# A change to a kernel

A Trainium2 kernel in raw Bass. Each change is traced through the code before it is run; then its result is given, and at the end why.

## The inputs

From the reference program:

~~~python
kernel_name = 'mk_seq_postln_d1_jaxref_r8_30e129'
~~~

The reference program's inputs, by name, type and shape:

~~~text
L0_attn_x: float32 [16, 512, 128]
L0_attn_w_qkv: float32 [128, 384]
L0_attn_b_qkv: float32 [384]
L0_attn_w_proj: float32 [128, 128]
L0_attn_b_proj: float32 [128]
L0_ffn_attn_nw: float32 [128]
L0_ffn_attn_nb: float32 [128]
L0_ffn_wg: float32 [128, 8]
L0_ffn_inter_w: float32 [8, 128, 512]
L0_ffn_inter_b: float32 [8, 512]
L0_ffn_output_w: float32 [8, 512, 128]
L0_ffn_output_b: float32 [8, 128]
L0_ffn_res_inter_w: float32 [128, 512]
L0_ffn_res_inter_b: float32 [512]
L0_ffn_res_output_w: float32 [512, 128]
L0_ffn_res_output_b: float32 [128]
L0_ffn_res_coef: float32 [128, 2]
~~~

## The kernel

This version passes the check below. Parts that the changes do not touch are left out, as marked.

~~~python
from contextlib import ExitStack
import concourse.bass as bass
from concourse import mybir
F32 = mybir.dt.float32
F32R = mybir.dt.float32r
BF16 = mybir.dt.bfloat16
U32 = mybir.dt.uint32
ALU = mybir.AluOpType
ACT = mybir.ActivationFunctionType
AX = mybir.AxisListType
P = 128
LN_EPS = 1e-5
GATE_LN_EPS = 1e-12
def build(nc, x_tok, x_T, w_attn, b_proj, small, inter_w, output_w, res_w, res_out_w, consts, out):
    NB, T, D = x_tok.shape
    J = T // P
    E, _, I = inter_w.shape
    IC = I // P
    S = NB * T
    CAP = max(4, -(-S // E))
    TPE = CAP // T
    NG = E + 2
    assert D == P and J == 4 and TPE == 2 and NB % 2 == 0
    slots_dram = nc.dram_tensor("slots_dram", [S, D], F32).ap()
    moe_dram = nc.dram_tensor("moe_dram", [S + 1, D], F32).ap()
    MS = 4
# ... lines 27 to 34 left out
    with ExitStack() as ctx:
        def sb(name, shape, dt=F32):
            return ctx.enter_context(nc.sbuf_tensor(name, shape, dt))
        def sem(name):
            return ctx.enter_context(nc.semaphore(name))
# ... lines 40 to 71 left out
        psum = [ctx.enter_context(nc.psum_tensor(f"bank{i}", [P, 512], F32)) for i in range(8)]
# ... lines 73 to 88 left out
        NT = E * TPE
# ... lines 90 to 104 left out
        back2_done = sem("back2_done")
        def wait(eng, s, n):
            if not isinstance(n, int) or n > 0:
                eng.wait_ge(s, n)
        EARLY = 2
        assert NB > 4 + EARLY
        def res_high(act, b, u):
            wait(act, in2_done, IC * (b - 1))
            act.activation(xH[:, u:u + 1], kept[:, bass.ds(b, 1), 1], ACT.Copy).then_inc(xH_ready, 1)
        def res_low(ve, b, u):
            ve.wait_ge(xH_ready, b + 1)
            wait(ve, in2_done, IC * (b - 1))
            ve.tensor_tensor(xL[:, u:u + 1], kept[:, bass.ds(b, 1), 1], xH[:, u:u + 1].bitcast(F32),
                             ALU.subtract).then_inc(xL_ready, 1)
        def res_up(pe, b, u, c):
            if c == 0:
                pe.wait_ge(xL_ready, b + 1)
            wait(pe, h2_ready, IC * (b - 1) + c + 1)
            q = slice(c * P, (c + 1) * P)
            pe.matmul(psum[c][:], resH[:, q], xH[:, u], start=True, stop=False)
            pe.matmul(psum[c][:], resL[:, q], xH[:, u], start=False, stop=False)
            pe.matmul(psum[c][:], resH[:, q], xL[:, u], start=False, stop=True).then_inc(in2_done, 1)
        def res_gelu(act, b, u, c):
            act.wait_ge(in2_done, IC * b + c + 1)
            wait(act, out2_done, b - 1)
            act.activation(h2[:, u, c], psum[c][:], ACT.Gelu_apprx_tanh, bias=res_bias[:, c:c + 1])\
                .then_inc(h2_ready, 1)
        def res_down(pe, b, u, c):
            if c == 0:
                wait(pe, rT_ready, b - 1)
            pe.wait_ge(h2_ready, IC * b + c + 1)
            mm = pe.matmul(psum[4 + 3 * u][:], res_out[:, c], h2[:, u, c], start=(c == 0), stop=(c == IC - 1))
            if c == IC - 1:
                mm.then_inc(out2_done, 1)
        def res_outT(act, b, u):
            act.wait_ge(out2_done, b + 1)
            wait(act, back2_done, b - 1)
            act.activation(rT[:, u], psum[4 + 3 * u][:], ACT.Identity, bias=res_obcol).then_inc(rT_ready, 1)
# ... lines 143 to 147 left out
        def load_tile(sp, t, u):
            wait(sp, sT_done, t - 1)
            sp.dma_start(s_in[:, u].rearrange("p j d -> p (j d)"), slots_t[:, bass.ds(t, 1)])\
                .then_inc(s_loaded[u], 16)
# ... lines 152 to 159 left out
        with ExitStack() as c1:
            def sb1(name, shape, dt=F32):
                return c1.enter_context(nc.sbuf_tensor(name, shape, dt))
            def sem1(name):
                return c1.enter_context(nc.semaphore(name))
# ... lines 165 to 235 left out
            xnT_ready = sem1("xnT_ready")
            xn_kept = [sem(f"xn_kept{i}") for i in range(2)]
            logit_done = sem1("logit_done")
            gate_step = sem1("gate_step")
# ... lines 240 to 243 left out
            GS = 12
            SS = 5
            W_DMAS = 3
            LAST = 3
            def real(b):
                return not isinstance(b, int) or 0 <= b < NB
            def schedule(eng, step):
                for i in range(5):
                    step(i, i % 2)
                with eng.Fori(0, (NB - 8) // 2) as n:
                    step(n * 2 + 5, 1)
                    step(n * 2 + 6, 0)
                for i in range(NB - 3, NB + LAST):
                    step(i, i % 2)
            with nc.Block() as block:
                @block.sync
                def _(sp):
                    def load_xt(b, u):
                        wait(sp, xtL_ready, b - 1)
                        sp.dma_start(xt_in[:, u], x_T[:, bass.ds(b * T, T)]).then_inc(xt_loaded[u], 16)
                    def load_x(b, u):
                        wait(sp, xb_ready, b - 1)
                        wait(sp, pv_done, b - 1)
                        sp.dma_start(x_in[:, u].rearrange("p j d -> p (j d)"),
                                     x_tok.rearrange("b (p j) d -> p b (j d)", j=J)[:, bass.ds(b, 1)])\
                            .then_inc(x_loaded[u], 16)
                    sp.dma_start(w_raw[:].rearrange("p n d -> p (n d)"), w_attn).then_inc(w_loaded, 16)
                    load_xt(0, 0)
                    load_xt(1, 1)
                    load_x(0, 0)
                    sp.dma_start(res_raw[:], res_w).then_inc(res_w_loaded, 16)
                    load_xt(2, 0)
                    slots_z = slots_dram.rearrange("(q p m r) d -> q p m (r d)", q=4, p=P, r=I // D)
                    def step(i, u):
                        v = 1 - u
                        if real(i + 3):
                            load_xt(i + 3, v)
                        if real(i + 1):
                            load_x(i + 1, v)
                        if real(i - 2):
                            sp.wait_ge(xnT_ready, i - 1)
                            sp.dma_start(kept[:, bass.ds(i - 2, 1)], xn_both[:, u]).then_inc(xn_kept[u], 16)
                        if isinstance(i, int) and i < 2:
                            sp.wait_ge(zero_set, 1)
                            for q in (2 * i, 2 * i + 1):
                                sp.dma_start(slots_z[q], zero_t[:].rearrange("p (a n) -> p a n", a=1)
                                             .broadcast_to([P, S // (4 * P * (I // D)), I])).then_inc(zeroed, 16)
                            if i == 1:
                                sp.dma_start(moe_dram[S:S + 1, :], zero_t[0:1, 0:D]).then_inc(zeroed, 16)
                    schedule(sp, step)
                    load_weights(sp, 0, 0)
                    load_weights(sp, 1, 1)
                    for k in range(2):
                        sp.wait_ge(xn_kept[k], 16 * NB // 2)
                    for k in range(2):
                        sp.wait_ge(scattered[k], 16 * J * NB // 2)
                    load_tile(sp, 0, 0)
                    load_tile(sp, 1, 1)
                @block.tensor
                def _(pe):
# ... lines 304 to 329 left out
                    def rank(b, u):
                        pe.wait_ge(mask_ready, b + 1)
                        pe.wait_ge(gate_step, GS * b + 1)
                        R = psum[7][:, 0:J * E].rearrange("p (j e) -> p j e", j=J)
# ... lines 334 to 379 left out
                    def step(i, u):
                        v = 1 - u
                        if real(i):
                            scores(i, u)
                        if real(i - 1):
                            values(i - 1, v, range(J - 1))
                        if real(i - 3):
                            rank(i - 3, v)
                        if real(i - 1):
                            values(i - 1, v, (J - 1,))
                        if isinstance(i, int) and i == NB + 1:
                            pe.wait_ge(res_loaded, 16)
                            pe.wait_ge(probT_ready, J * NB)
                            for c in range(IC):
                                res_down(pe, 0, 0, c)
                        if real(i + 1):
                            project(i + 1, v)
                        if real(i - 2):
                            turn_xn(i - 2, u)
                        if isinstance(i, int) and i == NB + 1:
                            res_up(pe, 1, 1, 0)
                        if real(i - 1):
                            out_proj(i - 1, v)
                        if real(i):
                            turn_probs(i, u, (0, 1))
                        if real(i - 2):
                            logits(i - 2, u)
                        if real(i):
                            turn_probs(i, u, (2, 3))
                        if isinstance(i, int) and i == NB:
                            pe.wait_ge(prob_ready, J * NB)
                            for c in range(IC):
                                res_up(pe, 0, 0, c)
                        if isinstance(i, int) and i == NB + 1:
                            for c in range(1, IC - 1):
                                res_up(pe, 1, 1, c)
                    schedule(pe, step)
                    res_up(pe, 1, 1, IC - 1)
                    pe.wait_ge(slot_step, SS * (NB - 1) + 1)
                    for c in range(IC):
                        res_down(pe, 1, 1, c)
                @block.scalar
                def _(act):
                    act.dma_start(vecs[:], small).then_inc(w_loaded, 16)
                    act.dma_start(bproj_row[:], b_proj.rearrange("(a d) -> a d", a=1)).then_inc(w_loaded, 16)
                    act.dma_start(cst[:], consts).then_inc(consts_loaded, 16)
                    act.dma_start(res_out[:], res_out_w.rearrange("(c p) d -> p c d", p=P)).then_inc(res_loaded, 16)
                    def x_high(b, u):
                        act.wait_ge(xt_loaded[u], (b // 2 + 1) * 16)
                        wait(act, scores_done, J * (b - 1))
                        act.activation(xtH[:, u], xt_in[:, u], ACT.Copy).then_inc(xtH_ready, 1)
                    def z_high(b, u):
                        act.wait_ge(z_done, b + 1)
                        wait(act, scores_done, J * (b - 1))
                        act.activation(zH[:, u], psum[0][:], ACT.Identity, bias=c_z[:]).then_inc(zH_ready, 1)
                    def exps(b, u):
                        for j in range(J):
                            act.wait_ge(max_ready, J * b + j + 1)
                            wait(act, t_done, J * (b - 1) + j + 1)
                            if j == 0:
                                wait(act, rinv_ready, b - 1)
                            act.activation(prob[:, j], psum[j][:], ACT.Exp, bias=nmax[:, u, j:j + 1],
                                           accum_out=rsum[:, u, j:j + 1]).then_inc(prob_ready, 1)
                    def normalise(b, u):
                        act.wait_ge(nb_ready, b + 1)
                        wait(act, xnT_done, b - 1)
                        wait(act, xn_kept[u], (b // 2) * 16)
                        wait(act, scattered[u], (b // 2) * 16 * J)
                        for j in range(J):
                            act.activation(xn[:, u, j], r1[:, u, j], ACT.Identity, bias=nb[:, u, j:j + 1],
                                           scale=rs[:, u, 0, j:j + 1]).then_inc(xn_ready, 1)
                    def gate_exp(b, u):
                        act.wait_ge(gate_step, GS * b + 4)
                        wait(act, gate_step, GS * (b - 1))
                        act.activation(gex[:, u], lgd[:], ACT.Exp).then_inc(gex_ready, 1)
                    def o_copy(b, u):
                        act.wait_ge(pv_done, b + 1)
                        wait(act, proj_done, b)
                        act.activation(oT[:], psum[6][:], ACT.Copy).then_inc(oT_ready, 1)
# ... lines 459 to 462 left out
                    def probT_copy(b, u, j):
                        act.wait_ge(t_done, J * b + j + 1)
                        wait(act, pv_done, b - 1)
                        act.activation(probT[:, u, :, j * P:(j + 1) * P],
                                       psum[4 + j % 2][:].rearrange("p (k q) -> p k q", k=J), ACT.Copy)\
                            .then_inc(probT_ready, 1)
                    x_high(0, 0)
                    act.wait_ge(prep, 6)
                    z_high(0, 0)
                    x_high(1, 1)
                    def step(i, u):
                        v = 1 - u
                        if real(i):
                            exps(i, u)
                        if isinstance(i, int) and i == NB + 1:
                            normalise(i - 2, u)
                        if real(i - 3):
                            gate_exp(i - 3, v)
                        if real(i - 2) and not (isinstance(i, int) and i == NB + 1):
                            normalise(i - 2, u)
                        if real(i + 2):
                            x_high(i + 2, u)
                        if real(i - 1):
                            o_copy(i - 1, v)
                        if real(i + 1):
                            z_high(i + 1, v)
                        if real(i - 2):
                            xnT_copy(i - 2, u)
                        if real(i):
                            for j in range(J):
                                probT_copy(i, u, j)
                        if isinstance(i, int) and NB - 1 <= i < NB - 1 + EARLY:
                            act.wait_ge(xn_kept[i - (NB - 1)], 16)
                            res_high(act, i - (NB - 1), i - (NB - 1))
                        if isinstance(i, int) and i == NB:
                            for c in range(IC):
                                res_gelu(act, 0, 0, c)
                        if isinstance(i, int) and i == NB + 1:
                            res_outT(act, 0, 0)
                    schedule(act, step)
                    for c in range(IC):
                        res_gelu(act, 1, 1, c)
                    res_outT(act, 1, 1)
                @block.vector
                def _(ve):
                    ve.memset(ones_b[:], 1.0).then_inc(prep, 1)
                    ve.memset(ones_row[:], 1.0).then_inc(prep, 1)
                    ve.wait_ge(prep_mm, 1)
                    scale = float(D) ** -0.5
                    ve.tensor_scalar(a_f[:], psum[0][:, 0:D], scale, None, ALU.mult).then_inc(prep, 1)
                    ve.wait_ge(prep, 3)
                    ve.tensor_copy(aH[:], a_f[:]).then_inc(prep, 1)
                    ve.wait_ge(prep, 4)
                    ve.tensor_tensor(aL[:], a_f[:], aH[:].bitcast(F32), ALU.subtract).then_inc(prep, 1)
                    ve.wait_ge(prep_mm, 4)
                    ve.tensor_scalar(c_z[:], psum[1][:, 0:1], scale, None, ALU.mult).then_inc(prep, 1)
                    ve.tensor_copy(w_vp[:], psum[2][:, 0:D]).then_inc(prep, 1)
                    ve.tensor_copy(b_vp[:], psum[3][:, 0:D]).then_inc(prep, 1)
                    ve.wait_ge(consts_loaded, 16)
                    ve.tensor_copy(ident_b[:], ident).then_inc(prep, 1)
                    ve.tensor_copy(upper_b[:], cst[:, P:2 * P]).then_inc(prep, 1)
                    ve.memset(tsum[:, 0], 0.0).then_inc(prep_w, 1)
                    ve.wait_ge(prep_w, 1)
                    ve.wait_ge(prep, 6)
                    def z_low(b, u):
                        ve.wait_ge(zH_ready, b + 1)
                        wait(ve, scores_done, J * (b - 1))
                        ve.scalar_tensor_tensor(zL[:, u], psum[0][:], c_z[:], zH[:, u].bitcast(F32),
                                                ALU.add, ALU.subtract).then_inc(zL_ready, 1)
                    def row_max(b, u, j):
                        ve.wait_ge(scores_done, J * b + j + 1)
# ... lines 534 to 541 left out
                    def slots_and_coefs(b, u):
                        s0, g0 = SS * b, GS * b
                        R = psum[7][:, 0:J * E].rearrange("p (j e) -> p j e", j=J)
# ... lines 545 to 569 left out
                    def slot_coef(b, u):
                        ve.wait_ge(gate_step, GS * (b + 1))
                        ve.scalar_tensor_tensor(coefs(b, 2), loc[:], float(CAP), cg[:, u], ALU.is_lt, ALU.mult)\
                            .then_inc(slot_step, 1)
# ... lines 574 to 577 left out
                    def x_norm(b, u):
                        ve.wait_ge(rinv_ready, b + 1)
                        ve.wait_ge(proj_done, b + 1)
                        ve.wait_ge(xb_ready, b + 1)
                        wait(ve, xn_ready, J * (b - 1))
                        for j in range(J):
                            ve.scalar_tensor_tensor(r1[:, u, j], psum[6][:, j * D:(j + 1) * D], rinv[:, j:j + 1],
                                                    xb[:, u, j], ALU.mult, ALU.add).then_inc(r1_ready, 1)
                        wait(ve, mom_step, MS * b)
                        for j in range(J):
                            ve.wait_ge(r1_ready, J * b + j + 1)
                            ve.bn_stats(stats[:, j], r1[:, u, j]).then_inc(stats_ready, 1)
                        ve.wait_ge(stats_ready, J * (b + 1))
                        wait(ve, nb_ready, b)
                        moments(ve, stats, mom, var, mom_step, MS * b)
                        ve.wait_ge(mom_step, MS * b + MS)
                        wait(ve, s_ready, b - 1)
                        ve.tensor_scalar(vq[:, u, 0:2],
                                         var[:].rearrange("p (a j) -> p a j", a=1).broadcast_to([P, 2, J]),
                                         1.0 + GATE_LN_EPS, GATE_LN_EPS * LN_EPS, ALU.mult, ALU.add)\
                            .then_inc(vq_ready, 1)
                        ve.tensor_scalar(vq[:, u, 2], var[:], LN_EPS, None, ALU.add).then_inc(vq_ready, 1)
                    def coefs(b, n):
                        return coef_all[:, bass.ds(b, 1), :, n]
                    def spread(t, n):
                        return t.rearrange("p (j a) -> p j a", a=1).broadcast_to([P, J, n])
                    def gate(b, u):
                        g0 = GS * b
                        def after(n):
                            ve.wait_ge(gate_step, g0 + n)
                        L = psum[7][:, 0:J * NG].rearrange("p (j e) -> p j e", j=J)
# ... lines 609 to 631 left out
                        ve.tensor_tensor(tsum[:, 1 - u], tsum[:, u], maskb[:, u], ALU.add).then_inc(gate_step, 1)
                    z_low(0, 0)
                    ve.wait_ge(res_w_loaded, 16)
                    ve.tensor_copy(resH[:], res_raw[:]).then_inc(prep_w, 1)
                    ve.wait_ge(prep_w, 2)
                    ve.tensor_tensor(resL[:], res_raw[:], resH[:].bitcast(F32), ALU.subtract).then_inc(prep_w, 1)
                    def step(i, u):
                        v = 1 - u
                        if real(i):
                            row_max(i, u, 0)
                            row_max(i, u, 1)
                        if real(i - 2):
                            norm_bias(i - 2, u)
                        if real(i):
                            row_max(i, u, 2)
                            row_max(i, u, 3)
                        if real(i - 3):
                            gate(i - 3, v)
                            slots_and_coefs(i - 3, v)
                        if real(i - 1):
                            row_sums(i - 1, v)
                        if real(i + 1):
                            z_low(i + 1, v)
                        if real(i - 3):
                            slot_coef(i - 3, v)
                        if real(i - 1):
                            x_norm(i - 1, v)
                        if isinstance(i, int) and NB - 1 <= i < NB - 1 + EARLY:
                            ve.wait_ge(xn_kept[i - (NB - 1)], 16)
                            res_low(ve, i - (NB - 1), i - (NB - 1))
                    schedule(ve, step)
                    ve.wait_ge(slot_step, SS * NB)
                    ve.wait_ge(gate_step, GS * NB)
                @block.gpsimd
                def _(po):
                    po.memset(zero_t[:], 0.0).then_inc(zero_set, 1)
                    po.memset(expo[:, 0:J], -0.5).then_inc(prep_g, 1)
                    po.memset(expo[:, J:2 * J], 0.5).then_inc(prep_g, 1)
                    po.memset(expo[:, 2 * J:3 * J], -0.5).then_inc(prep_g, 1)
                    po.memset(coef_mul[:], 1.0).then_inc(prep_g, 1)
                    po.wait_ge(prep_g, 4)
                    po.memset(coef_mul[:, :, 3], 2.0).then_inc(prep_g, 1)
                    po.wait_ge(w_loaded, 16 * W_DMAS)
                    po.tensor_copy(bv_b[:], b_v.broadcast_to([P, P])).then_inc(prep_g, 1)
                    po.wait_ge(prep_g, 6)
                    def x_low(b, u):
                        po.wait_ge(xtH_ready, b + 1)
                        wait(po, scores_done, J * (b - 1))
                        po.tensor_tensor(xtL[:, u], xt_in[:, u], xtH[:, u].bitcast(F32), ALU.subtract)\
                            .then_inc(xtL_ready, 1)
                    def x_bias(b, u):
                        po.wait_ge(x_loaded[u], (b // 2 + 1) * 16)
                        wait(po, r1_ready, J * (b - 1))
                        po.tensor_tensor(xb[:, u], x_in[:, u],
                                         b_vp[:].rearrange("p (a d) -> p a d", a=1).broadcast_to([P, J, D]),
                                         ALU.add).then_inc(xb_ready, 1)
                    def factors(b, u):
                        po.wait_ge(vq_ready, 2 * b + 2)
                        wait(po, xn_ready, J * (b - 1))
                        po.tensor_tensor(rs[:, u, 0], vq[:, u, 0], expo[:, 0:J], ALU.pow).then_inc(rs_ready, 1)
                        wait(po, s_ready, b - 1)
                        po.tensor_tensor(rs[:, u, 1:3], vq[:, u, 1:3],
                                         expo[:, J:3 * J].rearrange("p (a j) -> p a j", a=2), ALU.pow)\
                            .then_inc(rs_ready, 1)
                        po.wait_ge(rs_ready, 2 * b + 2)
                        po.tensor_tensor(coef_all[:, bass.ds(b, 1), :, 3], rs[:, u, 1], rs[:, u, 2], ALU.mult)\
                            .then_inc(s_ready, 1)
                    x_low(0, 0)
                    x_low(1, 1)
                    po.wait_ge(prep, 8)
                    def step(i, u):
                        v = 1 - u
                        if real(i - 2):
                            factors(i - 2, u)
                        if real(i):
                            x_bias(i, u)
                        if real(i + 2):
                            x_low(i + 2, u)
                        if real(i - 3):
                            if isinstance(i, int) and i == 3:
                                po.wait_ge(zeroed, 80)
                            scatter(po, i - 3, v)
                    schedule(po, step)
                    po.wait_ge(s_ready, NB)
                    po.wait_ge(slot_kept, NB)
        with ExitStack() as c2:
            def sb2(name, shape, dt=F32):
                return c2.enter_context(nc.sbuf_tensor(name, shape, dt))
            def sem2(name):
                return c2.enter_context(nc.semaphore(name))
# ... lines 722 to 750 left out
            def real(t):
                return not isinstance(t, int) or 0 <= t < NT
            def more(e):
                return not isinstance(e, int) or e < E
            def schedule(eng, step):
                for t in range(4):
                    step(t, t // 2, t)
                with eng.Fori(0, (NT - 8) // 4) as n:
                    for k in range(4):
                        step(n * 4 + (4 + k), n * 2 + (2 + k // 2), k)
                for t in range(NT - 4, NT + 2):
                    step(t, t // 2, t % 4)
            with nc.Block() as block:
                @block.sync
                def _(sp):
                    def store(t, u):
                        sp.wait_ge(e_ready, t + 1)
                        sp.dma_start(moe_t[:, bass.ds(t, 1)], e_out[:, u].rearrange("p j d -> p (j d)"))\
                            .then_inc(e_stored[u], 16)
                    def step(t, e, k):
                        if real(t + 2):
                            load_tile(sp, t + 2, k % 2)
                        if k % 2 == 1 and more(e + 2):
                            load_weights(sp, e + 2, k // 2)
                        if real(t - 2):
                            store(t - 2, k % 2)
                    schedule(sp, step)
                @block.tensor
                def _(pe):
                    def turn(t, k):
                        pe.wait_ge(s_loaded[k % 2], (t // 2 + 1) * 16)
                        wait(pe, sT_ready, t)
                        for j in range(J):
                            mm = pe.transpose(psum[6][:, j * P:(j + 1) * P], s_in[:, k % 2, j], ident)
                        mm.then_inc(sT_done, 1)
                    def up(t, e, k, c):
                        w = k // 2
                        if c == 0:
                            pe.wait_ge(sL_ready, t + 1)
                            pe.wait_ge(wiL_ready, e + 1)
                        wait(pe, h_ready, IC * (t - 1) + c + 1)
                        q = slice(c * P, (c + 1) * P)
                        pe.matmul(psum[c][:], wiH[:, w, q], sH[:, k % 2], start=True, stop=False)
                        pe.matmul(psum[c][:], wiL[:, w, q], sH[:, k % 2], start=False, stop=False)
                        pe.matmul(psum[c][:], wiH[:, w, q], sL[:, k % 2], start=False, stop=True).then_inc(in_done, 1)
                    def down(t, e, k, c):
                        w = k // 2
                        if c == 0:
                            pe.wait_ge(woL_ready, e + 1)
                            wait(pe, eT_ready, t)
                        pe.wait_ge(hL_ready, IC * t + c + 1)
                        pe.matmul(psum[4][:], woH[:, w, c], hH[:, k % 2, c], start=(c == 0), stop=False)
                        pe.matmul(psum[4][:], woL[:, w, c], hH[:, k % 2, c], start=False, stop=False)
                        pe.matmul(psum[4][:], woH[:, w, c], hL[:, k % 2, c], start=False, stop=(c == IC - 1))\
                            .then_inc(down_done, 1)
                    def back(t):
                        pe.wait_ge(eT_ready, t + 1)
                        wait(pe, e_ready, t)
                        for j in range(J):
                            mm = pe.transpose(psum[5][:, j * P:(j + 1) * P], eT[:, j * P:(j + 1) * P], ident)
                        mm.then_inc(back_done, 1)
                    turn(0, 0)
                    def step(t, e, k):
                        if real(t + 1):
                            turn(t + 1, (k + 1) % 4)
                        for c in range(IC):
                            if real(t):
                                up(t, e, k, c)
                            if isinstance(t, int) and t == NT:
                                pe.wait_ge(h_ready, IC * (NT - 1) + c + 1)
                                res_up(pe, EARLY, EARLY % 2, c)
                            if real(t - 1):
                                down(t - 1, e if k % 2 else e - 1, (k - 1) % 4, c)
                            if c == 1 and real(t - 2):
                                back(t - 2)
                    schedule(pe, step)
                @block.scalar
                def _(act):
                    def s_norm(t, u):
                        act.wait_ge(sT_done, t + 1)
                        wait(act, sL_ready, t)
                        act.activation(s_f[:], psum[6][:], ACT.Identity, bias=ln_b, scale=ln_w).then_inc(sT_ready, 1)
                    def gelu(t, e, k, c):
                        act.wait_ge(in_done, IC * t + c + 1)
                        if c == 0:
                            act.wait_ge(hb_ready, e + 1)
                        wait(act, hL_ready, IC * (t - 1) + c + 1)
                        act.activation(h[:, c], psum[c][:], ACT.Gelu_apprx_tanh,
                                       bias=hb[:, k // 2, c:c + 1]).then_inc(h_ready, 1)
                    def e_bias(t, w):
                        act.wait_ge(down_done, IC * (t + 1))
                        wait(act, back_done, t)
                        act.activation(eT[:], psum[4][:], ACT.Identity, bias=ob[:, w:w + 1]).then_inc(eT_ready, 1)
                    def e_copy(t, u):
                        act.wait_ge(back_done, t + 1)
                        wait(act, e_stored[u], (t // 2) * 16)
                        act.activation(e_out[:, u].rearrange("p j d -> p (j d)"), psum[5][:], ACT.Copy)\
                            .then_inc(e_ready, 1)
                    s_norm(0, 0)
                    def step(t, e, k):
                        if real(t + 1):
                            s_norm(t + 1, 1 - k % 2)
                        if isinstance(t, int) and t == NT - 1:
                            res_high(act, EARLY, EARLY % 2)
                        if real(t):
                            gelu(t, e, k, 0)
                            gelu(t, e, k, 1)
                        if isinstance(t, int) and t == NT:
                            for c in range(2):
                                res_gelu(act, EARLY, EARLY % 2, c)
                        if real(t - 2):
                            e_copy(t - 2, k % 2)
                        if real(t):
                            gelu(t, e, k, 2)
                            gelu(t, e, k, 3)
                        if isinstance(t, int) and t == NT:
                            res_high(act, EARLY + 1, (EARLY + 1) % 2)
                            for c in range(2, IC):
                                res_gelu(act, EARLY, EARLY % 2, c)
                        if real(t - 1):
                            e_bias(t - 1, (k - 1) % 4 // 2)
                    schedule(act, step)
                @block.gpsimd
                def _(po):
                    def split_out(e, w):
                        po.wait_ge(wo_loaded[w], (e // 2 + 1) * 16)
                        wait(po, down_done, IC * TPE * (e - 1))
                        po.tensor_tensor(woH[:, w], wo_in[:, w], zero_t[:, 0:I].rearrange("p (c d) -> p c d", c=IC), ALU.add).then_inc(woH_ready, 1)
                        po.wait_ge(woH_ready, e + 1)
                        po.tensor_tensor(woL[:, w], wo_in[:, w], woH[:, w].bitcast(F32), ALU.subtract)\
                            .then_inc(woL_ready, 1)
                    split_out(0, 0)
                    split_out(1, 1)
                    with po.Fori(0, (E - 2) // 2) as n:
                        split_out(n * 2 + 2, 0)
                        split_out(n * 2 + 3, 1)
                @block.vector
                def _(ve):
                    def prepare(e, w):
                        ve.wait_ge(wi_loaded[w], (e // 2 + 1) * 16)
                        wait(ve, in_done, IC * TPE * (e - 1))
                        ve.tensor_copy(wiH[:, w], wi_in[:, w]).then_inc(wiH_ready, 1)
                        ve.wait_ge(wiH_ready, e + 1)
                        ve.tensor_tensor(wiL[:, w], wi_in[:, w], wiH[:, w].bitcast(F32), ALU.subtract)\
                            .then_inc(wiL_ready, 1)
                        wait(ve, h_ready, IC * TPE * (e - 1))
                        ve.tensor_copy(hb[:, w:w + 1], e_bcol[:, bass.ds(e, 1)]).then_inc(hb_ready, 1)
                        wait(ve, eT_ready, TPE * (e - 1))
                        ve.tensor_copy(ob[:, w:w + 1], e_obcol[:, bass.ds(e, 1)]).then_inc(ob_ready, 1)
                    def s_split(t, u):
                        ve.wait_ge(sT_ready, t + 1)
                        wait(ve, in_done, IC * (t - 1))
                        ve.tensor_copy(sH[:, u], s_f[:]).then_inc(sH_ready, 1)
                        ve.wait_ge(sH_ready, t + 1)
                        ve.tensor_tensor(sL[:, u], s_f[:], sH[:, u].bitcast(F32), ALU.subtract).then_inc(sL_ready, 1)
                    def h_split(t, u, c):
                        ve.wait_ge(h_ready, IC * t + c + 1)
                        wait(ve, down_done, IC * (t - 2) + c + 1)
                        ve.tensor_copy(hH[:, u, c], h[:, c]).then_inc(hH_ready, 1)
                        ve.wait_ge(hH_ready, IC * t + c + 1)
                        ve.tensor_tensor(hL[:, u, c], h[:, c], hH[:, u, c].bitcast(F32), ALU.subtract)\
                            .then_inc(hL_ready, 1)
                    prepare(0, 0)
                    s_split(0, 0)
                    def step(t, e, k):
                        if real(t + 1):
                            s_split(t + 1, 1 - k % 2)
                        if isinstance(t, int) and NT - 1 <= t <= NT:
                            res_low(ve, EARLY + t - (NT - 1), (EARLY + t - (NT - 1)) % 2)
                        if real(t):
                            for c in range(IC):
                                h_split(t, k % 2, c)
                                if c == 1 and k % 2 == 0 and more(e + 1):
                                    prepare(e + 1, 1 - k // 2)
                    schedule(ve, step)
                    ve.wait_ge(ob_ready, E)
        with ExitStack() as c3:
            def sb3(name, shape, dt=F32):
                return c3.enter_context(nc.sbuf_tensor(name, shape, dt))
            def sem3(name):
                return c3.enter_context(nc.semaphore(name))
            idx = sb3("idx", [P, 2, J], U32)
            gcoef = sb3("gcoef", [P, 2, J])
            coef = sb3("coef", [P, 2, J, 4])
            moe = sb3("moe", [P, 2, J, D])
            y0 = sb3("y0", [P, 2, J, D])
            y1 = sb3("y1", [P, J, D])
            y2 = sb3("y2", [P, 2, J, D])
            st2 = sb3("st2", [P, J, 6])
            mom2 = sb3("mom2", [P, J, 3])
            mean2 = sb3("mean2", [P, 2, J])
            var2 = sb3("var2", [P, J])
            ve2 = sb3("ve2", [P, 2, J])
            rs2 = sb3("rs2", [P, 2, J])
            res = sb3("res", [P, 2, J, D])
            idx_ready = sem3("idx_ready")
            gcoef_ready = sem3("gcoef_ready")
            coef_ready = sem3("coef_ready")
            gathered = [sem3(f"gathered{i}") for i in range(2)]
            y0_ready = sem3("y0_ready")
            y1_ready = sem3("y1_ready")
            y2_ready = sem3("y2_ready")
            st2_ready = sem3("st2_ready")
            mom2_step = sem3("mom2_step")
            mean2_ready = sem3("mean2_ready")
            ve2_ready = sem3("ve2_ready")
            rs2_ready = sem3("rs2_ready")
            res_ready = sem3("res_ready")
            stored = [sem3(f"stored{i}") for i in range(2)]
            out_v = out.rearrange("b (p j) d -> p b (j d)", j=J)
            def real(b):
                return not isinstance(b, int) or 0 <= b < NB
            def late(b, first=EARLY):
                return not isinstance(b, int) or first <= b < NB
            def schedule(eng, step):
                for b in range(EARLY, 4):
                    step(b, b % 2)
                with eng.Fori(0, (NB - 6) // 2) as n:
                    step(n * 2 + 4, 0)
                    step(n * 2 + 5, 1)
                for b in range(NB - 2, NB + 3):
                    step(b, b % 2)
            with nc.Block() as block:
                @block.tensor
                def _(pe):
                    def back(b, u):
                        pe.wait_ge(rT_ready, b + 1)
                        wait(pe, y1_ready, J * (b - 1))
                        for j in range(J):
                            mm = pe.transpose(psum[5 + u][:, j * P:(j + 1) * P], rT[:, u, j * P:(j + 1) * P], ident)
                        mm.then_inc(back2_done, 1)
                    def step(b, u):
                        for c in range(IC):
                            if late(b, EARLY + 1):
                                res_up(pe, b, u, c)
                            if late(b - 1):
                                res_down(pe, b - 1, 1 - u, c)
                            if c == 1 and real(b - 2):
                                back(b - 2, u)
                    schedule(pe, step)
                @block.scalar
                def _(act):
                    def weigh(b, u):
                        act.wait_ge(gcoef_ready, b + 1)
                        act.wait_ge(gathered[u], (b // 2 + 1) * 16 * J)
                        wait(act, y1_ready, J * (b - 1))
                        for j in range(J):
                            act.activation(y0[:, u, j], moe[:, u, j], ACT.Copy, scale=gcoef[:, u, j:j + 1])\
                                .then_inc(y0_ready, 1)
                    def step(b, u):
                        for c in range(IC):
                            if late(b, EARLY + 1):
                                res_gelu(act, b, u, c)
                        if isinstance(b, int) and b == EARLY + 1:
                            weigh(0, 0)
                        if late(b - 1):
                            res_outT(act, b - 1, 1 - u)
                        if late(b + 2):
                            res_high(act, b + 2, u)
                        if real(b - 2) and not (isinstance(b, int) and b == EARLY):
                            weigh(b - 2, u)
                    schedule(act, step)
                @block.gpsimd
                def _(po):
                    def index(b, u):
                        wait(po, gathered[u], (b // 2) * 16 * J)
                        po.tensor_copy(idx[:, u:u + 1], slot_all[:, bass.ds(b, 1)]).then_inc(idx_ready, 1)
                    def gcoefs(b, u):
                        po.tensor_tensor(gcoef[:, u:u + 1], coef_all[:, bass.ds(b, 1), :, 2],
                                         coef_mul[:, :, 0].rearrange("p (a j) -> p a j", a=1), ALU.mult)\
                            .then_inc(gcoef_ready, 1)
                    def coefs(b, u):
                        wait(po, y2_ready, J * (b - 1))
                        po.tensor_tensor(coef[:, u:u + 1], coef_all[:, bass.ds(b, 1)],
                                         coef_mul[:].rearrange("p (a j) n -> p a j n", a=1), ALU.mult)\
                            .then_inc(coef_ready, 1)
                    def gather(b, u):
                        for j in range(J):
                            po.indirect_dma_start(out=moe[:, u, j], out_offset=None, in_=moe_dram,
                                                  in_offset=bass.IndirectOffsetOnAxis(ap=idx[:, u, j:j + 1], axis=0),
                                                  bounds_check=S, oob_is_err=False).then_inc(gathered[u], 16)
                    def factor(b, u):
                        po.wait_ge(ve2_ready, b + 1)
                        wait(po, res_ready, J * (b - 1))
                        po.tensor_tensor(rs2[:, u], ve2[:, u], expo[:, 0:J], ALU.pow).then_inc(rs2_ready, 1)
                    index(0, 0)
                    index(1, 1)
                    coefs(0, 0)
                    po.wait_ge(idx_ready, 2)
                    for k in range(2):
                        po.wait_ge(e_stored[k], 16 * NT // 2)
                    gcoefs(0, 0)
                    gather(0, 0)
                    gcoefs(1, 1)
                    gather(1, 1)
                    def step(b, u):
                        if real(b):
                            index(b, u)
                        if real(b - 1):
                            coefs(b - 1, 1 - u)
                        if real(b):
                            po.wait_ge(idx_ready, b + 1)
                            po.wait_ge(y0_ready, J * (b - 1))
                            gcoefs(b, u)
                            gather(b, u)
                        if real(b - 2):
                            factor(b - 2, u)
                    schedule(po, step)
                @block.vector
                def _(ve):
                    def total(b, u):
                        ve.wait_ge(back2_done, b + 1)
                        ve.wait_ge(y0_ready, J * (b + 1))
                        ve.wait_ge(coef_ready, b + 1)
                        wait(ve, y2_ready, J * b)
                        for j in range(J):
                            ve.scalar_tensor_tensor(y1[:, j], psum[5 + u][:, j * D:(j + 1) * D], coef[:, u, j, 0:1],
                                                    y0[:, u, j], ALU.mult, ALU.add).then_inc(y1_ready, 1)
                        wait(ve, res_ready, J * (b - 1))
                        for j in range(J):
                            ve.wait_ge(y1_ready, J * b + j + 1)
                            ve.scalar_tensor_tensor(y2[:, u, j], kept[:, bass.ds(b, 1), 0, j * D:(j + 1) * D],
                                                    coef[:, u, j, 3:4], y1[:, j],
                                                    ALU.mult, ALU.add).then_inc(y2_ready, 1)
                        wait(ve, mean2_ready, b)
                        for j in range(J):
                            ve.wait_ge(y2_ready, J * b + j + 1)
                            ve.bn_stats(st2[:, j], y2[:, u, j]).then_inc(st2_ready, 1)
                        ve.wait_ge(st2_ready, J * (b + 1))
                        moments(ve, st2, mom2, var2, mom2_step, MS * b)
                        ve.tensor_scalar(mean2[:, u], mom2[:, :, 0], 0.5, None, ALU.mult).then_inc(mean2_ready, 1)
                        ve.wait_ge(mom2_step, MS * b + MS)
                        wait(ve, rs2_ready, b - 1)
                        ve.tensor_scalar(ve2[:, u], var2[:], LN_EPS, None, ALU.add).then_inc(ve2_ready, 1)
                    def norm(b, u):
                        ve.wait_ge(mean2_ready, b + 1)
                        ve.wait_ge(rs2_ready, b + 1)
                        wait(ve, stored[u], (b // 2) * 16)
                        for j in range(J):
                            ve.tensor_scalar(res[:, u, j], y2[:, u, j], mean2[:, u, j:j + 1], rs2[:, u, j:j + 1],
                                             ALU.subtract, ALU.mult).then_inc(res_ready, 1)
                    def step(b, u):
                        if late(b + 2):
                            res_low(ve, b + 2, u)
                        if real(b - 2):
                            total(b - 2, u)
                        if real(b - 3):
                            norm(b - 3, 1 - u)
                    schedule(ve, step)
                @block.sync
                def _(sp):
                    def step(b, u):
                        if real(b - 3):
                            sp.wait_ge(res_ready, J * (b - 2))
                            sp.dma_start(out_v[:, bass.ds(b - 3, 1)], res[:, 1 - u].rearrange("p j d -> p (j d)"))\
                                .then_inc(stored[1 - u], 16)
                    schedule(sp, step)
                    for k in range(2):
                        sp.wait_ge(stored[k], 16 * NB // 2)
_OUT = (16, 512, 128)
def kernel(**inputs):
    import numpy as np
    import concourse.bacc as bacc
    from concourse.bass_utils import run_bass_kernel_spmd
    a = {k.removeprefix("L0_"): np.asarray(v) for k, v in inputs.items()}
    x = a["attn_x"]
    NB, T, D = x.shape
    P_, J = 128, T // 128
    E, _, I = a["ffn_inter_w"].shape
    w = a["attn_w_qkv"]
# ... lines 1121 to 1124 left out
    consts[:, 2 * P_:] = np.tile(E - np.arange(E), J)
# ... lines 1126 to 1140 left out
    args = {n: nc.dram_tensor(n, v.shape, mybir.dt.from_np(v.dtype), kind="ExternalInput").ap()
            for n, v in arrays.items()}
    out = nc.dram_tensor("out", _OUT, F32, kind="ExternalOutput").ap()
# ... lines 1144 to 1147 left out
~~~

## The check

Each version is built for the chip and then run in the instruction-level simulator with its race detector on. The run must end, and the outputs must be finite and agree with the reference within bounds. A version can fail by a data race, a semaphore race, a deadlock, NaN or inf, wrong values, a read of memory that it has not written, or a refusal by the build. The simulator fills memory that was never written with NaN and refuses most reads of bytes that still belong to an earlier tile. The race detector takes semaphore waits and drains, with what follows from them, as order. Queue order serves between TensorE's matmuls and transposes, except in the row-tile case below; on another engine it does not order a compute instruction's write after an earlier compute instruction's read, whatever the distance. It also counts as data races, when nothing orders them, two engines on one PSUM bank and 32-partition quadrant, reads included; two matmuls from different row tiles of one tiling mode into one bank and quadrant; and two Pool instructions in which different Q7 cores both read or both write the same 16 partitions, the cores being counted from each operand's start partition. A wait on an engine's compute instruction covers its earlier compute instructions. Most reads of SBUF or PSUM bytes last written under another tensor's name are refused, padding included.

## Change 1, to the kernel above

~~~diff
--- before.py
+++ after.py
@@ -418,6 +418,8 @@
                     pe.wait_ge(slot_step, SS * (NB - 1) + 1)
                     for c in range(IC):
                         res_down(pe, 1, 1, c)
+                    for c in range(IC):
+                        res_up(pe, EARLY, EARLY % 2, c)
                 @block.scalar
                 def _(act):
                     act.dma_start(vecs[:], small).then_inc(w_loaded, 16)
@@ -491,9 +493,10 @@
                         if real(i):
                             for j in range(J):
                                 probT_copy(i, u, j)
-                        if isinstance(i, int) and NB - 1 <= i < NB - 1 + EARLY:
-                            act.wait_ge(xn_kept[i - (NB - 1)], 16)
-                            res_high(act, i - (NB - 1), i - (NB - 1))
+                        if isinstance(i, int) and NB - 1 <= i <= NB - 1 + EARLY:
+                            b = i - (NB - 1)
+                            act.wait_ge(xn_kept[b % 2], 16 * (b // 2 + 1))
+                            res_high(act, b, b % 2)
                         if isinstance(i, int) and i == NB:
                             for c in range(IC):
                                 res_gelu(act, 0, 0, c)
@@ -503,6 +506,8 @@
                     for c in range(IC):
                         res_gelu(act, 1, 1, c)
                     res_outT(act, 1, 1)
+                    for c in range(IC):
+                        res_gelu(act, EARLY, EARLY % 2, c)
                 @block.vector
                 def _(ve):
                     ve.memset(ones_b[:], 1.0).then_inc(prep, 1)
@@ -656,9 +661,10 @@
                             slot_coef(i - 3, v)
                         if real(i - 1):
                             x_norm(i - 1, v)
-                        if isinstance(i, int) and NB - 1 <= i < NB - 1 + EARLY:
-                            ve.wait_ge(xn_kept[i - (NB - 1)], 16)
-                            res_low(ve, i - (NB - 1), i - (NB - 1))
+                        if isinstance(i, int) and NB - 1 <= i <= NB - 1 + EARLY:
+                            b = i - (NB - 1)
+                            ve.wait_ge(xn_kept[b % 2], 16 * (b // 2 + 1))
+                            res_low(ve, b, b % 2)
                     schedule(ve, step)
                     ve.wait_ge(slot_step, SS * NB)
                     ve.wait_ge(gate_step, GS * NB)
@@ -818,7 +824,7 @@
                                 up(t, e, k, c)
                             if isinstance(t, int) and t == NT:
                                 pe.wait_ge(h_ready, IC * (NT - 1) + c + 1)
-                                res_up(pe, EARLY, EARLY % 2, c)
+                                res_up(pe, EARLY + 1, (EARLY + 1) % 2, c)
                             if real(t - 1):
                                 down(t - 1, e if k % 2 else e - 1, (k - 1) % 4, c)
                             if c == 1 and real(t - 2):
@@ -851,22 +857,22 @@
                         if real(t + 1):
                             s_norm(t + 1, 1 - k % 2)
                         if isinstance(t, int) and t == NT - 1:
-                            res_high(act, EARLY, EARLY % 2)
+                            res_high(act, EARLY + 1, (EARLY + 1) % 2)
                         if real(t):
                             gelu(t, e, k, 0)
                             gelu(t, e, k, 1)
                         if isinstance(t, int) and t == NT:
                             for c in range(2):
-                                res_gelu(act, EARLY, EARLY % 2, c)
+                                res_gelu(act, EARLY + 1, (EARLY + 1) % 2, c)
                         if real(t - 2):
                             e_copy(t - 2, k % 2)
                         if real(t):
                             gelu(t, e, k, 2)
                             gelu(t, e, k, 3)
                         if isinstance(t, int) and t == NT:
-                            res_high(act, EARLY + 1, (EARLY + 1) % 2)
+                            res_high(act, EARLY + 2, EARLY % 2)
                             for c in range(2, IC):
-                                res_gelu(act, EARLY, EARLY % 2, c)
+                                res_gelu(act, EARLY + 1, (EARLY + 1) % 2, c)
                         if real(t - 1):
                             e_bias(t - 1, (k - 1) % 4 // 2)
                     schedule(act, step)
@@ -916,7 +922,8 @@
                         if real(t + 1):
                             s_split(t + 1, 1 - k % 2)
                         if isinstance(t, int) and NT - 1 <= t <= NT:
-                            res_low(ve, EARLY + t - (NT - 1), (EARLY + t - (NT - 1)) % 2)
+                            b = EARLY + 1 + t - (NT - 1)
+                            res_low(ve, b, b % 2)
                         if real(t):
                             for c in range(IC):
                                 h_split(t, k % 2, c)
@@ -963,11 +970,11 @@
             def late(b, first=EARLY):
                 return not isinstance(b, int) or first <= b < NB
             def schedule(eng, step):
-                for b in range(EARLY, 4):
+                for b in range(EARLY, 6):
                     step(b, b % 2)
-                with eng.Fori(0, (NB - 6) // 2) as n:
-                    step(n * 2 + 4, 0)
-                    step(n * 2 + 5, 1)
+                with eng.Fori(0, (NB - 8) // 2) as n:
+                    step(n * 2 + 6, 0)
+                    step(n * 2 + 7, 1)
                 for b in range(NB - 2, NB + 3):
                     step(b, b % 2)
             with nc.Block() as block:
@@ -981,11 +988,11 @@
                         mm.then_inc(back2_done, 1)
                     def step(b, u):
                         for c in range(IC):
-                            if late(b, EARLY + 1):
+                            if late(b, EARLY + 2):
                                 res_up(pe, b, u, c)
                             if late(b - 1):
                                 res_down(pe, b - 1, 1 - u, c)
-                            if c == 1 and real(b - 2):
+                            if c == (IC - 1 if isinstance(b, int) and b == EARLY + 2 else 1) and real(b - 2):
                                 back(b - 2, u)
                     schedule(pe, step)
                 @block.scalar
@@ -999,15 +1006,16 @@
                                 .then_inc(y0_ready, 1)
                     def step(b, u):
                         for c in range(IC):
-                            if late(b, EARLY + 1):
+                            if late(b, EARLY + 2):
                                 res_gelu(act, b, u, c)
-                        if isinstance(b, int) and b == EARLY + 1:
+                        if isinstance(b, int) and b == EARLY + 2:
                             weigh(0, 0)
+                            weigh(1, 1)
                         if late(b - 1):
                             res_outT(act, b - 1, 1 - u)
-                        if late(b + 2):
+                        if late(b + 2, EARLY + 3):
                             res_high(act, b + 2, u)
-                        if real(b - 2) and not (isinstance(b, int) and b == EARLY):
+                        if real(b - 2) and not (isinstance(b, int) and b < EARLY + 2):
                             weigh(b - 2, u)
                     schedule(act, step)
                 @block.gpsimd
@@ -1090,7 +1098,7 @@
                             ve.tensor_scalar(res[:, u, j], y2[:, u, j], mean2[:, u, j:j + 1], rs2[:, u, j:j + 1],
                                              ALU.subtract, ALU.mult).then_inc(res_ready, 1)
                     def step(b, u):
-                        if late(b + 2):
+                        if late(b + 2, EARLY + 3):
                             res_low(ve, b + 2, u)
                         if real(b - 2):
                             total(b - 2, u)
~~~

### Trace

1. Hunks in order.
 - PE, first block: `res_up(pe, 2, 0, c)` is added after `res_down(pe, 1, 1, c)`. It touches banks 0-3, xH/xL slot 0 and in2_done.
 - ACT and VE, first block: the range gains i = NB+1, so `res_high` and `res_low` run for b = 2, with waits on xn_kept[0] at 32.
 - ACT tail: `res_gelu(act, 2, 0, c)` is added after `res_outT(act, 1, 1)`. It touches h2 slot 0 and h2_ready.
 - Second block: every residual index moves up by one (res_up/gelu 3, high/low 3 and 4).
 - Third block: the static prefix becomes b = 2..5 and the loop starts at 6. res_up/gelu begin at 4 and high/low at 5. back(2) moves to c = 3, and weigh(0), weigh(1) and weigh(2) all sit in step 4.

2. Constants. out is (16, 512, 128), so NB = 16 and J = 4. The assert TPE = 2 gives CAP = 1024, E = 8 and NT = 16. `gelu(..., 3)` and `range(2, IC)` fit IC = 4.

3. Is the wait on xn_kept[0] at 32 a semaphore race? Even batches increment it: b = 0 makes 16 and b = 2 makes 32. Batch 4's copy waits `xnT_ready`, which follows `normalise(4, 0)`, and that one has `wait(act, xn_kept[u], (b // 2) * 16)` = 32. Only copies 0 and 2 can therefore make 32. kept[2] is written by the DMA at i = 4 under this count. For b = 0 and 1 the formula still gives 16. The local `b` in `step` hides nothing else in the printed step bodies.

4. Is xH/xL slot 0 free for batch 2? `res_high` waits in2_done >= IC*(2-1) = 4, the end of res_up(0), issued at i = 16. res_low(0) also reads xH slot 0. It precedes res_up(0) through `pe.wait_ge(xL_ready, 1)`, so the same wait covers it. res_low(2) waits xH_ready 3 and in2_done 4. Both are covered.

5. Can i = 17 lock up? ACT reaches res_high(2) after normalise(15), gate_exp(14) and xnT_copy(15). VE reaches res_low(2) after norm_bias(15), gate(14), slots_and_coefs(14) and slot_coef(14). PE's printed i = 17 waits involving this chain are h2_ready 1..4 (gelu(0) at i = 16) and xL_ready 2 (res_low(1) at i = 16). None needs xH_ready 3 or xL_ready 3. The bodies of gate, slots_and_coefs and turn_xn are partly unseen, but they do not use the new values. VE's i = 18 work comes after res_low(2), which needs only ACT's i = 17, and ACT's i = 17 needs nothing from VE's i = 18.

6. PE tail. res_up(1, 3) waits h2_ready 4. res_down(1) waits slot_step 5*15+1 = 76 and then h2_ready 5..8. The new res_up(2, 0, c) waits xL_ready 3 and h2_ready 4*1+c+1 = 5+c. gelu(1, c) has thus finished reading bank c before it is overwritten. Each group opens with start=True in its own bank, and in2_done reaches 12.
 ACT tail: gelu(1), then outT(1) waiting out2_done 2, then gelu(2, c) waiting in2_done 9+c and out2_done 1. The latter frees h2 slot 0 from res_down(0). PE's res_up(2) does not wait for anything past gelu(1), so there is no cycle. h2_ready ends at 12.

7. Block boundary. gelu(2, c) reads banks 0-3 last on ACT, and PE sends no further wait for it in the first block. The second block's `up(0)` writes bank c, and `wait(pe, h_ready, IC * (t - 1) + c + 1)` is non-positive for t = 0, so it is empty. Is that a bank conflict even with no help from the Block exit? `up` at c = 0 waits `sL_ready` 1. That comes from VE's s_split(0), which waited `sT_ready` 1, an increment on ACT's s_norm(0, 0). s_norm(0) follows gelu(2, 3) on ACT, and a wait on an engine's compute instruction covers its earlier compute instructions. The chain orders all four reads before the write. turn(0) writes bank 6, which gelu(2) does not touch. The residual buffers were already used in both blocks, so they outlive the first block's scope.

8. Second block, t = 15. ACT res_high(3, 1) waits in2_done 8 and res_low(3) waits xH_ready 4 and in2_done 8. Both counts are reached. kept[3] and kept[4] landed before SP's final xn_kept waits in the first block.
 t = 16: PE res_up(3, 1, c) waits xL_ready 4, h2_ready 9+c (already 12) and h_ready 61+c. gelu(3, c) waits in2_done 13+c and out2_done 2, and 2 is what the first block produced. res_high(4, 0) waits in2_done 12, the end of res_up(2), before overwriting slot 0. `EARLY % 2` = 0 agrees with 4 % 2. e_copy(14) between the gelus waits back_done 15, issued at c = 1 after res_up(3, 1), and gelu(3, 1) needs only that res_up. VE's res_low(4) waits xH_ready 5; PE's down(15) uses h_split(15) from VE's previous step. No cycle.

9. Third block coverage. The static steps are 2,3,4,5; the loop has (16-8)//2 = 4 trips giving 6..13; the tail is 14..18. res_high/res_low run at b = 3 for 5, 4 for 6, 5 for 7, then the loop for 8..15, and b = 14 is refused by `late(16)`. res_up and gelu run for 4..15, res_down and outT for 2..15. Nothing is missed or doubled.

10. First trips by hand.
 - PE b = 2: back(0), rT_ready 1.
 - PE b = 3: res_down(2, 0, c) into bank 4, waits rT_ready 1 and h2_ready 9+c. The earlier reader e_bias(15) was covered by PE's back(15) with eT_ready 16. Then back(1) at c = 1.
 - ACT b = 3: outT(2) waits out2_done 3 and back2_done 1; res_high(5) waits in2_done 16, met.
 - PE b = 4: res_up(4) waits xL_ready 5 and h2_ready 13+c; res_down(3) into bank 7 waits rT_ready 2, which covers outT(1)'s read.
 - ACT b = 4: gelu(4, c) waits in2_done 17..20, then weigh(0), weigh(1).

11. Does back(2) deadlock? It waits y1_ready 4, from total(0), which needs y0_ready 4 from weigh(0), after gelu(4, 3), which needs in2_done 20. At c = 3 `res_up` is issued before `back`, so 20 is reached first. At c = 1 this would have closed a cycle; the changed condition avoids it. back(2)'s rT_ready 3 is outT(2).

12. Pool b = 2 waits y0_ready 4 before gather(2), and b = 3 waits 8 before gather(3). weigh(0) and weigh(1) need only the initial gathers (64 each) and gcoef_ready 1 and 2. weigh(2) waits gathered[0] 128 and y1_ready 4, so y0 and moe slot 0 are safely reused. VE b = 3: res_low(5) waits xH_ready 6 (ACT b = 3), then total(1) waits back2_done 2, y0_ready 8 and coef_ready 2. VE b = 4: res_low(6) waits xH_ready 7, after outT(3) with out2_done 4, issued before back(2). This moves.

13. b = 5: back(3) at c = 1 waits rT_ready 4 (ACT b = 4) and y1_ready 8 (total(1), VE b = 3). gelu(5, c) follows res_up(5, c). A middle trip b = 8: back(6) waits y1_ready 20, total(4) at VE b = 6, fed by weigh(4) at ACT b = 6. The last, b = 17: back(15) waits y1_ready 56, total(13) at VE b = 15. All are earlier steps.

14. Weighing. No operand kind, tensor or allocation is new, and every batch gets the same arithmetic. The riskiest new access is gelu(2)'s read of banks 0-3 across the block boundary, closed by `ve.wait_ge(sT_ready, t + 1)` followed by `pe.wait_ge(sL_ready, t + 1)`. The step 4 order in the third block is the next risk, and it closes through c = IC - 1. The forecast is a pass, with the unseen bodies as the remaining doubt.

Verdict before the run: it passes the check (chance of passing: 88 in 100).

### Result

The version passed the check.

## Why change 1 passed

A near version deadlocked:

~~~text
DeadlockException: Deadlock detected!
simulate(): machine quiescent with 34 timeline(s) still parked — deadlock:
  core 0 I-5044: parked on SemWait { wait: SyncWait { sync_type: semaphore, id: 190, ant_name: Some("y1_ready"), wait_mode: sem_ge_imm, wait_value: Some(4), wait_reg: None }, receive_overhead_ns: 29 }
  core 0 I-5300: parked on SemWait { wait: SyncWait { sync_type: semaphore, id: 118, ant_name: Some("in2_done"), wait_mode: sem_ge_imm, wait_value: Some(19), wait_reg: None }, receive_overhead_ns: 4 }
[cut]
~~~

From that version to this one:

~~~diff
--- before.py
+++ after.py
@@ -993,5 +993,5 @@
                             if late(b - 1):
                                 res_down(pe, b - 1, 1 - u, c)
-                            if c == 1 and real(b - 2):
+                            if c == (IC - 1 if isinstance(b, int) and b == EARLY + 2 else 1) and real(b - 2):
                                 back(b - 2, u)
                     schedule(pe, step)
~~~

The tightest place is step `b` = 4 of the third block, where `weigh(0, 0)` and `weigh(1, 1)` now stand on ACT behind `res_gelu(act, 4, 0, c)`. These wait for in2_done 17 to 20. On TensorE, `back(2, 0)` waits for y1_ready 4, which `total(0, 0)` supplies only after y0_ready 4 from `weigh(0, 0)`. The condition `c == (IC - 1 if isinstance(b, int) and b == EARLY + 2 else 1)` puts `back(2, 0)` behind all four `res_up(pe, 4, 0, c)`. in2_done therefore reaches 20 first, and the chain moves.

The near version called `back(2, 0)` at c = 1. Only two `res_up` of batch 4 were issued by then, so in2_done stood at 18. Its message shows both ends: I-5044 parked on y1_ready 4 and I-5300 parked on in2_done 19, the wait of `res_gelu` at c = 2. The line that differs cuts this cycle.

In the kernel before the change, `weigh(0, 0)` ran at `b` = 3, where `back(1, 1)` has no positive y1_ready wait.

The rule comes from the code and the message: an in-order queue stuck at a wait issues nothing behind it, so an increment must not stand behind a wait that depends on it.

On a chip. No chip run of this version is shown, and a pass in the simulator leaves that open.

The trace in hindsight. The forecast was right. Step 11 decided it: it follows `back(2)` through total(0), weigh(0) and in2_done 20, and predicts the cycle at c = 1 that the near version shows. Step 2 is false in "The assert TPE = 2 gives CAP = 1024, E = 8 and NT = 16": with S = 8192, E = 6, 7 or 8 all give TPE = 2. E = 8 comes from the printed shape of `L0_ffn_inter_w`, [8, 128, 512], as does I = 512, from which IC = 4 follows. The values for t = 15 and 16 in step 8 rest on this. Steps 3 and 5 lean on left-out bodies, among them turn_xn and xnT_copy. The pass settles, for this simulator, the doubts about unseen bodies and the read of banks 0-3 across the block boundary.

To carry over. When a change moves an engine's increments behind new semaphore waits in the same step, follow each queue in issue order: the work that meets those waits must be issued before any wait on the other queue that depends on the moved increments. Check the first special-cased step by hand.
